# A change to a kernel

A Trainium2 kernel in raw Bass. Each change is traced through the code before it is run; then its result is given, and at the end why.

## The inputs

The reference program's inputs, by name, type and shape:

~~~text
L0_attn_x: float32 [16, 256, 128]
L0_attn_W_attn: float32 [128, 384]
L0_attn_b_attn: float32 [384]
L0_attn_W_proj: float32 [128, 128]
L0_attn_b_proj: float32 [128]
L0_attn_bias_table: float32 [32, 16]
L0_ffn_base_w: float32 [128, 128]
L0_ffn_base_b: float32 [128]
L0_ffn_lora_A: float32 [128, 8]
L0_ffn_lora_B: float32 [8, 8, 128]
L0_ffn_router_w: float32 [8, 128]
L0_ffn_router_b: float32 [8]
L1_attn_Wq: float32 [512, 128]
L1_attn_Wk: float32 [512, 128]
L1_attn_Wv: float32 [1024, 128]
L1_attn_Wg: float32 [1024, 128]
L1_attn_Wo: float32 [128, 1024]
L1_attn_gn_weight: float32 [1024]
L1_attn_gn_bias: float32 [1024]
L1_ffn_router_w: float32 [16, 128]
L1_ffn_bias: float32 [16]
L1_ffn_gate_w: float32 [16, 128, 128]
L1_ffn_up_w: float32 [16, 128, 128]
L1_ffn_down_w: float32 [16, 128, 128]
L1_ffn_sh_gate_w: float32 [128, 256]
L1_ffn_sh_up_w: float32 [128, 256]
L1_ffn_sh_down_w: float32 [256, 128]
~~~

## The kernel

This version passes the check below. Parts that the changes do not touch are left out, as marked.

~~~python
from contextlib import ExitStack
import concourse.bass as bass
from concourse import mybir
P = 128
F32 = mybir.dt.float32
F32R = mybir.dt.float32r
BF16 = mybir.dt.bfloat16
ALU = mybir.AluOpType
ACT = mybir.ActivationFunctionType
AX = mybir.AxisListType
BATCHES, T, C = 16, 256, 128
TILES = BATCHES * T // P
LN_EPS = 1e-5
GROUP = 4
GROUPS = TILES // GROUP
GT = GROUP * P
# ... lines 17 to 36 left out
def new_sem(nc, used, name):
    used.append(nc.alloc_semaphore(name=name))
# ... lines 39 to 59 left out
def ffn_lora_phase(nc, tag, banks, used, x_res, ident, neg_half, w, background, x_first=None, x_rest=None, split=None):
    U = 4
    with ExitStack() as ctx:
        def sb(name, shape, dt=F32):
            return ctx.enter_context(nc.sbuf_tensor(f"{tag}_{name}", shape, dt))
        bank = bank_taker(banks)
# ... lines 66 to 83 left out
        ps_t = bank([P, 2, GT])
# ... lines 85 to 155 left out
                        gate[:, p, j, :].unsqueeze(2).to_broadcast([P, LORA_E, LORA_R]),
                        mid[:, p, j, :].unsqueeze(1).to_broadcast([P, LORA_E, LORA_R]), ALU.mult)
                last.then_inc(om_ready, 1)
            def residual(it, u):
                dve.wait_ge(y_ready, count(it, u))
                xg = x_group(it, u).rearrange("p j c -> p (j c)")
                dve.scalar_tensor_tensor(xg, ps_y[:, u % 2, :], 0.5, xg, ALU.mult, ALU.add).then_inc(x_updated, 1)
            software_pipeline(dve, GROUPS // U, U, [
                (3, normalise), (2, router_shift), (4, layernorm), (2, gates), (0, residual)])
        @block.gpsimd
        def _(pool):
            def inverse_std(it, u):
                pool.wait_ge(aggr_done, count(it, u))
                pool.nop(nofuse=True)
                pool.tensor_scalar(var_eps[:, u % 2, :], mv[:, u % 2, :, 1], LN_EPS, None, ALU.add).then_inc(eps_added, 1)
                pool.wait_ge(eps_added, count(it, u))
                pool.tensor_tensor(rstd[:, u % 2, :], var_eps[:, u % 2, :], neg_half[:, 0:GROUP], ALU.pow).then_inc(rstd_done, 1)
            software_pipeline(pool, GROUPS // U, U, [
                (4, inverse_std)] + beside(pool, 1))
        @block.tensor
        def _(pe):
            def transpose_x(it, u):
                pe.wait_ge(xn_ready, count(it, u))
                wait_free(pe, xnT_ready, count(it, u, 2))
                for j in range(GROUP):
                    last = pe.transpose(ps_t[:, u % 2, j * P:(j + 1) * P], xn[:, u % 2, j, :], ident[:, :])
                last.then_inc(xn_transposed, 1)
            def router_and_mid(it, u):
                pe.wait_ge(xnT_ready, count(it, u))
                wait_free(pe, shifted_ready, count(it, u, 1))
                for j in range(GROUP):
                    last = pe.matmul(ps_small[:, j, :], xnT[:, u % 4, j * P:(j + 1) * P], w["router_a"], start=True, stop=True)
                last.then_inc(small_ready, 1)
            def transpose_om(it, u):
                pe.wait_ge(om_ready, count(it, u))
                wait_free(pe, omT_ready, count(it, u, 2))
                for j in range(GROUP):
                    last = pe.transpose(ps_o[:, u % 2, j * P:(j + 1) * P], om[:, u % 2, j, :], ident[:, :])
                last.then_inc(om_transposed, 1)
            def project(it, u):
                pe.wait_ge(omT_ready, count(it, u))
                wait_free(pe, x_updated, count(it, u, 2))
                for j in range(GROUP):
                    y = ps_y[:, u % 2, j * P:(j + 1) * P]
                    pe.matmul(y, xnT[:, u % 4, j * P:(j + 1) * P], w["base_T"], start=True, stop=False)
                    last = pe.matmul(y, omT[:, u % 2, j * P:(j + 1) * P], w["lora_rows"], start=False, stop=True)
                last.then_inc(y_ready, 1)
            pe.wait_ge(ones_ready, 2)
            software_pipeline(pe, GROUPS // U, U, [
                (3, transpose_x), (1, transpose_om), (3, router_and_mid), (1, project)])
        @block.scalar
        def _(act):
            def copy_xT(it, u):
                act.wait_ge(xn_transposed, count(it, u))
                wait_free(act, y_ready, count(it, u, 4))
                act.copy(xnT[:, u % 4, :], ps_t[:, u % 2, :]).then_inc(xnT_ready, 1)
            def exponent(it, u):
                act.wait_ge(shifted_ready, count(it, u))
                act.activation(expd[:, u % 2], shifted[:, u % 2], ACT.Exp).then_inc(exp_ready, 1)
            def copy_omT(it, u):
                act.wait_ge(om_transposed, count(it, u))
                wait_free(act, y_ready, count(it, u, 2))
                act.copy(omT[:, u % 2, :], ps_o[:, u % 2, :]).then_inc(omT_ready, 1)
            software_pipeline(act, GROUPS // U, U, [
                (2, exponent), (3, copy_xT), (1, copy_omT)] + beside(act, 0))
MOE_E, MOE_G, MOE_K = 16, 4, 4
MOE_EPG = MOE_E // MOE_G
MOE_F = 128
MOE_SHARED = 2
MOE_SCALE = 2.5
PAD, PICKED, PICKED_BELOW = -3.0e38, -3.3e38, -3.2e38
PAIRS_OF_GROUPS = ((0, 1), (0, 2), (0, 3), (1, 2), (1, 3), (2, 3))
CLASSES = len(PAIRS_OF_GROUPS)
TOKENS = TILES * P
BLOCKS = (TOKENS + CLASSES * (P - 1)) // P
CLASS_ROWS = TOKENS
SLOT_ROWS = (CLASSES - 1) * CLASS_ROWS + BLOCKS * P
# ... lines 233 to 239 stand in the diff
    f = np.float32
    steps = np.arange(CLASSES - 1)
    above = np.tile(P * np.arange(TILES, dtype=f)[None], (CLASSES, 1))
    upto = (np.arange(CLASSES)[None] <= steps[:, None]).astype(f)
    block = np.tile(np.arange(BLOCKS, dtype=f)[:, None], (1, CLASSES - 1))
    pairs = np.array(PAIRS_OF_GROUPS, dtype=f) * f(HALF)
    coef = np.stack([np.zeros(CLASSES - 1, f), np.diff(pairs[:, 0]), np.diff(pairs[:, 1])])
    base = np.stack([P * np.arange(BLOCKS, dtype=f), np.full(BLOCKS, pairs[0, 0]), np.full(BLOCKS, pairs[0, 1])])
    pad = np.zeros((P, ROW), f)
    pad.view(np.int32)[:, ROW_TOKEN] = TOKENS + np.arange(P)
    region = np.tile((CLASS_ROWS * np.arange(CLASSES, dtype=f))[None], (P, 1))
    rank = np.concatenate([np.triu(np.ones((P, P), f), 1), np.ones((P, P), f)], axis=1)
    return dict(moe_above=above.reshape(1, -1), moe_upto=upto.reshape(1, -1), moe_block=block.reshape(1, -1),
                moe_coef=coef.reshape(1, -1), moe_base=base.reshape(1, -1), moe_pad=pad, moe_region=region, moe_rank=rank)
MOE_TABLES = {"above": [1, CLASSES, TILES], "upto": [1, CLASSES - 1, CLASSES], "block": [1, BLOCKS, CLASSES - 1],
              "coef": [1, 3, CLASSES - 1], "base": [1, 3, BLOCKS], "region": [P, CLASSES]}
def moe_phase(nc, tag, banks, used, x_res, ident, neg_half, w, slots, y_rows, background, split=None, finish=None):
    with ExitStack() as ctx:
        def sb(name, shape, dt=F32):
            return ctx.enter_context(nc.sbuf_tensor(f"{tag}_{name}", shape, dt))
        block_table = sb("block_table", [1, 3, BLOCKS], mybir.dt.int32)
        moe_route(nc, tag, banks, used, x_res, ident, neg_half, w, slots, block_table, background)
        moe_blocks(nc, tag, banks, used, x_res, ident, w, slots, y_rows, block_table, split, finish)
def moe_route(nc, tag, banks, used, x_res, ident, neg_half, w, slots, block_table, background):
    I32 = mybir.dt.int32
    with ExitStack() as ctx:
        def sb(name, shape, dt=F32):
            return ctx.enter_context(nc.sbuf_tensor(f"{tag}_{name}", shape, dt))
        bank = bank_taker(banks)
        def sem(name):
            return new_sem(nc, used, f"{tag}_{name}")
        SG = SEG * MOE_G
        stats = sb("stats", [P, TILES, 6])
        mv = sb("mv", [P, TILES, 2])
        var_eps = sb("var_eps", [P, TILES])
        rstd = sb("rstd", [P, TILES])
        shift = sb("shift", [P, TILES])
        rows = sb("rows", [P, TILES, ROW])
        x_hi = sb("x_hi", [P, GROUPS, GT], F32R)
        x_lo = sb("x_lo", [P, GROUPS, GT], F32R)
        silu_l = sb("silu_l", [P, SEG, MOE_E])
        tanh_l = sb("tanh_l", [P, SEG, MOE_E])
        inv_l = sb("inv_l", [P, SEG, MOE_E])
        not_low = sb("not_low", [P, SEG, MOE_E])
        score = sb("score", [P, SEG, MOE_E])
        biased = sb("biased", [P, SEG, MOE_E])
        pair_max = sb("pair_max", [P, SG, 2])
        pair_min = sb("pair_min", [P, SG, 2])
        first = sb("first", [P, SG])
        low_max = sb("low_max", [P, SG])
        high_min = sb("high_min", [P, SG])
        second = sb("second", [P, SG])
        group_score = sb("group_score", [P, SEG, MOE_G])
        above = sb("above", [P, SG, MOE_G])
        tied = sb("tied", [P, SG, MOE_G])
        rank = sb("rank", [P, SG])
        kept = sb("kept", [P, SG])
        kept_minus = sb("kept_minus", [P, SG])
        kept_score = sb("kept_score", [P, SEG, MOE_E])
        masked = sb("masked", [P, SEG, MOE_E + MOE_K])
        top8 = sb("top8", [P, SEG, 8])
        wanted = sb("wanted", [P, SEG, 8])
        replaced = sb("replaced", [P, SEG, MOE_E + MOE_K])
        picked = sb("picked", [P, SEG, MOE_E])
        total = sb("total", [P, SEG])
        total_eps = sb("total_eps", [P, SEG])
        inv = sb("inv", [P, SEG])
        inv_scaled = sb("inv_scaled", [P, SEG])
        combine = sb("combine", [P, SEG, MOE_E])
        hot = sb("hot", [P, TILES, CLASSES], BF16)
        first_of = sb("first_of", [P, SEG, MOE_G])
        second_of = sb("second_of", [P, SEG, MOE_G])
        row_of = sb("row_of", [P, SEG, CLASSES])
        row_picked = sb("row_picked", [P, SEG, CLASSES])
        row_f = sb("row_f", [P, SEG])
        row_i = sb("row_i", [P, TILES], I32)
        counts = sb("counts", [1, CLASSES])
        above_count = sb("above_count", [1, CLASSES, TILES])
        blocks_of = sb("blocks_of", [1, CLASSES])
        upto_of = sb("upto_of", [1, CLASSES - 1, CLASSES])
        upto_sum = sb("upto_sum", [1, CLASSES - 1])
        step = sb("step", [1, BLOCKS, CLASSES - 1])
        coef = sb("coef", [1, 3, CLASSES - 1])
        jumps = sb("jumps", [1, BLOCKS, CLASSES - 1])
        jump_sum = sb("jump_sum", [1, 3, BLOCKS])
        gated = sb("gated", [P, 2, MOE_SHARED * MOE_F])
        actT = sb("actT", [P, 2, MOE_SHARED * MOE_F])
        ps_t, ps_lr, ps_hu = bank([P, 2, GT]), bank([P, 2, 512]), bank([P, 2, 512])
# ... lines 328 to 338 stand in the diff
        x_hi_ready, x_split, score_ready = sem("x_hi_ready"), sem("x_split"), sem("score_ready")
        routed, logitT_ready, logits_transposed = sem("routed"), sem("logitT_ready"), sem("logits_transposed")
        topk_step, hot_ready, ranked = sem("topk_step"), sem("hot_ready"), sem("ranked")
        route_step, rows_ready, scattered = sem("route_step"), sem("rows_ready"), sem("scattered")
        table_step = sem("table_step")
        hu_ready, gated_ready, act_ready, act_transposed = sem("hu_ready"), sem("gated_ready"), sem("act_ready"), sem("act_transposed")
        actT_ready, down_done, shared_added = sem("actT_ready"), sem("down_done"), sem("shared_added")
        block = ctx.enter_context(nc.Block())
        def wait_free(engine, semaphore, value):
            if value > 0:
                engine.wait_ge(semaphore, value)
        def x_group(g):
            return x_res[:, g * GROUP:(g + 1) * GROUP, :]
        @block.sync
        def _(sync):
            background(sync)
        @block.vector
        def _(dve):
            dve.memset(masked[:, :, MOE_E:], PAD).then_inc(pads_set, 1)
            dve.memset(wanted[:, :, MOE_K:], PAD).then_inc(pads_set, 1)
            dve.memset(first_of[:, :, MOE_G - 1:], 0.0).then_inc(pads_set, 1)
            def layernorm(g):
                for j in range(g * GROUP, (g + 1) * GROUP):
                    last = dve.bn_stats(stats[:, j, :], x_res[:, j, :])
                last.then_inc(stats_done, 1)
                dve.wait_ge(stats_done, g + 1)
                dve.nop(nofuse=True)
                for j in range(g * GROUP, (g + 1) * GROUP):
                    last = dve.bn_aggr(mv[:, j, :], stats[:, j, :])
                last.then_inc(aggr_done, 1)
            def shift_of(g):
                at = slice(g * GROUP, (g + 1) * GROUP)
                dve.wait_ge(rstd_done, g + 1)
                dve.scalar_tensor_tensor(shift[:, at], mv[:, at, 0], -1.0, rstd[:, at], ALU.mult, ALU.mult).then_inc(shift_done, 1)
            def split_x(g):
                dve.wait_ge(x_hi_ready, g + 1)
                dve.tensor_tensor(x_lo[:, g, :], ps_t[:, g % 2, :], x_hi[:, g, :].bitcast(F32), ALU.subtract).then_inc(x_split, 1)
            def topk_ops(s):
                per_token = [P, SG, MOE_G]
                s4 = biased[:, :, :].rearrange("p j (g e) -> p (j g) e", e=MOE_EPG)
                gs = group_score[:, :, :]
                def others(dst):
                    return dst[:, :, :].rearrange("p (j g) h -> p j g h", g=MOE_G)
                def compare(dst, op):
                    shape = [P, SEG, MOE_G, MOE_G]
                    return dve.tensor_tensor(others(dst), gs.unsqueeze(2).to_broadcast(shape),
                                             gs.unsqueeze(3).to_broadcast(shape), op)
                k4 = kept_score[:, :, :].rearrange("p j (g e) -> p (j g) e", e=MOE_EPG)
                m4 = masked[:, :, 0:MOE_E].rearrange("p j (g e) -> p j g e", e=MOE_EPG)
                j4 = [P, SEG, MOE_G, MOE_EPG]
                def by_group(tensor):
                    return tensor[:, :, :].rearrange("p (j g) h -> p j (g h)", g=MOE_G)
                return [
                    lambda: dve.tensor_scalar(not_low[:, :, :], ps_logit(s), -1.0, None, ALU.is_ge),
                    lambda: dve.reciprocal(inv_l[:, :, :], ps_logit(s)),
                    lambda: dve.tensor_tensor(score[:, :, :], silu_l[:, :, :], inv_l[:, :, :], ALU.mult),
                    lambda: dve.tensor_scalar(tanh_l[:, :, :], tanh_l[:, :, :], 0.5, 0.5, ALU.mult, ALU.add),
                    lambda: [dve.nop(nofuse=True), dve.copy_predicated(score[:, :, :], not_low[:, :, :].bitcast(I32), tanh_l[:, :, :])],
                    lambda: dve.tensor_tensor(biased[:, :, :], score[:, :, :], w["bias"][:, :].unsqueeze(1).to_broadcast([P, SEG, MOE_E]), ALU.add),
                    lambda: dve.tensor_tensor(pair_max[:, :, :], s4[:, :, 0:4:2], s4[:, :, 1:4:2], ALU.max),
                    lambda: dve.tensor_tensor(pair_min[:, :, :], s4[:, :, 0:4:2], s4[:, :, 1:4:2], ALU.min),
                    lambda: dve.tensor_tensor(first[:, :], pair_max[:, :, 0], pair_max[:, :, 1], ALU.max),
                    lambda: dve.tensor_tensor(high_min[:, :], pair_max[:, :, 0], pair_max[:, :, 1], ALU.min),
                    lambda: dve.tensor_tensor(low_max[:, :], pair_min[:, :, 0], pair_min[:, :, 1], ALU.max),
                    lambda: dve.tensor_tensor(second[:, :], high_min[:, :], low_max[:, :], ALU.max),
                    lambda: dve.tensor_tensor(gs.rearrange("p j g -> p (j g)"), first[:, :], second[:, :], ALU.add),
                    lambda: compare(above, ALU.is_gt),
                    lambda: compare(tied, ALU.is_equal),
                    lambda: dve.tensor_tensor(by_group(tied), by_group(tied),
                                              w["before"][:, :].unsqueeze(1).to_broadcast([P, SEG, MOE_G * MOE_G]), ALU.mult),
                    lambda: dve.tensor_tensor(above[:, :, :], above[:, :, :], tied[:, :, :], ALU.add),
                    lambda: dve.tensor_reduce(rank[:, :], above[:, :, :], AX.X, ALU.add),
                    lambda: dve.tensor_scalar(kept[:, :], rank[:, :], 2.0, None, ALU.is_lt),
                    lambda: dve.tensor_scalar(kept_minus[:, :], kept[:, :], 1.0, None, ALU.subtract),
                    lambda: dve.tensor_tensor(k4, s4, kept[:, :].unsqueeze(2).to_broadcast(per_token), ALU.mult),
                    lambda: dve.tensor_tensor(
                        m4, kept_score[:, :, :].rearrange("p j (g e) -> p j g e", e=MOE_EPG),
# ... lines 416 to 420 left out
                    lambda: dve.tensor_scalar(picked[:, :, :], replaced[:, :, 0:MOE_E], PICKED_BELOW, None, ALU.is_lt),
# ... lines 422 to 426 left out
                    lambda: dve.tensor_tensor(combine[:, :, :], picked[:, :, :],
                                              inv_scaled[:, :].unsqueeze(2).to_broadcast([P, SEG, MOE_E]), ALU.mult),
                ]
            TOPK = 32
            def topk(s, lo, hi):
                ops = topk_ops(s)
                assert len(ops) == TOPK
                if lo == 0:
                    dve.wait_ge(score_ready, s + 1)
                    if s == 0:
                        dve.wait_ge(pads_set, 3)
                for i in range(lo, min(hi, TOPK)):
                    if i > 0:
                        dve.wait_ge(topk_step, s * TOPK + i)
                    last = ops[i]()
                    if isinstance(last, list):
                        last = last[-1]
                    last.then_inc(topk_step, 1)
            def classes(s):
                k = kept[:, :].rearrange("p (j g) -> p j g", g=MOE_G)
                at = slice(s * SEG, (s + 1) * SEG)
                dve.wait_ge(topk_step, (s + 1) * TOPK)
# ... lines 449 to 453 left out
            def weights_of_row(s):
                k = kept[:, :].rearrange("p (j g) -> p j g", g=MOE_G)
                at = slice(s * SEG, (s + 1) * SEG)
                pairs = [P, SEG, MOE_G, MOE_EPG]
                def spread(dst):
                    return dst[:, :, :].rearrange("p j (g e) -> p j g e", e=MOE_EPG)
                def over_groups(src):
                    return src[:, :, :].rearrange("p j (g e) -> p j e g", e=MOE_EPG)
                dve.tensor_copy(first_of[:, :, 0:1], k[:, :, 0:1])
                dve.tensor_tensor(first_of[:, :, 1:2], k[:, :, 1:2], k[:, :, 0:1], ALU.is_gt)
                dve.tensor_copy(first_of[:, :, 2:3], hot[:, at, 5:6]).then_inc(route_step, 1)
                dve.wait_ge(route_step, s * ROUTE + 1)
                dve.tensor_tensor(second_of[:, :, :], k, first_of[:, :, :], ALU.subtract).then_inc(route_step, 1)
                dve.tensor_tensor(spread(inv_l), spread(combine), first_of[:, :, :].unsqueeze(3).to_broadcast(pairs), ALU.mult).then_inc(route_step, 1)
                dve.wait_ge(route_step, s * ROUTE + 2)
                dve.tensor_tensor(spread(not_low), spread(combine), second_of[:, :, :].unsqueeze(3).to_broadcast(pairs), ALU.mult).then_inc(route_step, 1)
                dve.wait_ge(route_step, s * ROUTE + 3)
                dve.tensor_reduce(rows[:, at, ROW_C:ROW_C + MOE_EPG], over_groups(inv_l), AX.X, ALU.add).then_inc(route_step, 1)
                dve.wait_ge(route_step, s * ROUTE + 4)
                dve.tensor_reduce(rows[:, at, ROW_C + MOE_EPG:ROW_TOKEN], over_groups(not_low), AX.X, ALU.add).then_inc(route_step, 1)
            def row_numbers(s):
                at = slice(s * SEG, (s + 1) * SEG)
                shape = [P, SEG, CLASSES]
                dve.wait_ge(ranked, s + 1)
                dve.tensor_tensor(row_of[:, :, :], ps_rank(s).rearrange("p (j c) -> p j c", c=CLASSES),
                                  w["region"][:, :].unsqueeze(1).to_broadcast(shape), ALU.add).then_inc(route_step, 1)
                dve.wait_ge(route_step, s * ROUTE + 7)
                dve.tensor_tensor(row_picked[:, :, :], row_of[:, :, :], hot[:, at, :], ALU.mult).then_inc(route_step, 1)
                dve.wait_ge(route_step, s * ROUTE + 8)
                dve.tensor_reduce(row_f[:, :], row_picked[:, :, :], AX.X, ALU.add).then_inc(route_step, 1)
                dve.wait_ge(route_step, s * ROUTE + 9)
                dve.tensor_copy(row_i[:, at], row_f[:, :]).then_inc(route_step, 1)
                dve.wait_ge(route_step, s * ROUTE + 10)
                dve.nop(nofuse=True).then_inc(rows_ready, 1)
            def fill_block_table():
                steps = [1, BLOCKS, CLASSES - 1]
                dve.tensor_reduce(counts[:, :], ps_total[0:1].rearrange("p (t c) -> p c t", c=CLASSES), AX.X, ALU.add).then_inc(table_step, 1)
                dve.wait_ge(table_step, 1)
                dve.tensor_tensor(above_count[:, :, :], counts[:, :].unsqueeze(2).to_broadcast([1, CLASSES, TILES]), w["above"][:, :, :], ALU.is_gt).then_inc(table_step, 1)
                dve.wait_ge(table_step, 2)
                dve.tensor_reduce(blocks_of[:, :], above_count[:, :, :], AX.X, ALU.add).then_inc(table_step, 1)
                dve.tensor_copy(coef[:, :, :], w["coef"][:, :, :]).then_inc(table_step, 1)
                dve.wait_ge(table_step, 4)
                dve.tensor_tensor(upto_of[:, :, :], blocks_of[:, :].unsqueeze(1).to_broadcast([1, CLASSES - 1, CLASSES]), w["upto"][:, :, :], ALU.mult).then_inc(table_step, 1)
                dve.tensor_scalar(coef[:, 0, :], blocks_of[:, 0:CLASSES - 1], -float(P), float(CLASS_ROWS), ALU.mult, ALU.add).then_inc(table_step, 1)
                dve.wait_ge(table_step, 6)
                dve.tensor_reduce(upto_sum[:, :], upto_of[:, :, :], AX.X, ALU.add).then_inc(table_step, 1)
                dve.wait_ge(table_step, 7)
                dve.tensor_tensor(step[:, :, :], w["block"][:, :, :], upto_sum[:, :].unsqueeze(1).to_broadcast(steps), ALU.is_ge).then_inc(table_step, 1)
                dve.wait_ge(table_step, 8)
                for i in range(3):
                    dve.tensor_tensor(jumps[:, :, :], step[:, :, :], coef[:, i, :].unsqueeze(1).to_broadcast(steps), ALU.mult).then_inc(table_step, 1)
                    dve.wait_ge(table_step, 9 + 2 * i)
                    dve.tensor_reduce(jump_sum[:, i, :], jumps[:, :, :], AX.X, ALU.add).then_inc(table_step, 1)
                    dve.wait_ge(table_step, 10 + 2 * i)
                dve.tensor_tensor(block_table[:, :, :], jump_sum[:, :, :], w["base"][:, :, :], ALU.add)
            def multiply(t):
                dve.wait_ge(gated_ready, t + 1)
                dve.tensor_tensor(gated[:, t % 2, :], ps_hu[:, t % 2, 256:512], gated[:, t % 2, :], ALU.mult).then_inc(act_ready, 1)
            def add_shared(g):
                dve.wait_ge(down_done, (g + 1) * GROUP)
                dve.wait_ge(xn_ready, g + 1)
                xg = x_group(g).rearrange("p j c -> p (j c)")
                dve.scalar_tensor_tensor(xg, ps_y[:, :], 0.5, xg, ALU.mult, ALU.add).then_inc(shared_added, 1)
            def shared(lo, hi):
                for t in range(lo, hi):
                    multiply(t)
                    if t % GROUP == 2 and t > GROUP:
                        add_shared(t // GROUP - 1)
            layernorm(0)
            for g in range(GROUPS):
                if g + 1 < GROUPS:
                    layernorm(g + 1)
                shift_of(g)
                if g >= 2:
                    split_x(g - 2)
            split_x(GROUPS - 2)
# ... lines 531 to 538 stand in the diff
                weights_of_row(s)
                shared(done, done + 1)
                row_numbers(s)
                shared(done + 1, done + 2)
                done += 2
            fill_block_table()
            shared(done, TILES)
            add_shared(GROUPS - 1)
        @block.gpsimd
        def _(pool):
            pool.iota(rows[:, :, ROW_TOKEN:ROW_TOKEN + 1].bitcast(I32), [[P, TILES], [0, 1]], base=0, channel_multiplier=1).then_inc(tokens_ready, 1)
            pool.memset(rows[:, :, ROW_TOKEN + 1:], 0.0).then_inc(tokens_ready, 1)
            def inverse_std(g):
                at = slice(g * GROUP, (g + 1) * GROUP)
                pool.wait_ge(aggr_done, g + 1)
                pool.nop(nofuse=True)
                pool.tensor_scalar(var_eps[:, at], mv[:, at, 1], LN_EPS, None, ALU.add).then_inc(eps_added, 1)
                pool.wait_ge(eps_added, g + 1)
                pool.tensor_tensor(rstd[:, at], var_eps[:, at], neg_half[:, 0:GROUP], ALU.pow).then_inc(rstd_done, 1)
            def scatter(t):
                pool.indirect_dma_start(slots, bass.IndirectOffsetOnAxis(row_i[:, t:t + 1], 0), rows[:, t, :], None).then_inc(scattered, 16)
            for g in range(GROUPS):
                inverse_std(g)
            pool.wait_ge(tokens_ready, 2)
            pool.wait_ge(w["slots_filled"], w["slots_filled_at"])
            for s in range(SEGS):
                pool.wait_ge(rows_ready, s + 1)
                pool.wait_ge(xn_ready, (s + 1) * SEG // GROUP)
                for t in range(s * SEG, (s + 1) * SEG):
                    scatter(t)
            pool.wait_ge(scattered, TILES * 16)
        @block.scalar
        def _(act):
            def normalise(g):
                act.wait_ge(shift_done, g + 1)
                for j in range(g * GROUP, (g + 1) * GROUP):
                    last = act.activation(rows[:, j, 0:C], x_res[:, j, :], ACT.Identity, bias=shift[:, j:j + 1], scale=rstd[:, j:j + 1])
                last.then_inc(xn_ready, 1)
            def copy_x_hi(g):
                act.wait_ge(xn_transposed, g + 1)
                act.copy(x_hi[:, g, :], ps_t[:, g % 2, :]).then_inc(x_hi_ready, 1)
            def copy_logitT(g):
                act.wait_ge(routed, g + 1)
                wait_free(act, logits_transposed, g - 1)
                act.copy(logitT[g % 2], ps_hu[0:MOE_E, g % 2, :]).then_inc(logitT_ready, 1)
            def sigmoid(s):
                act.wait_ge(logits_transposed, (s + 1) * SEG // GROUP)
                wait_free(act, topk_step, (s - 1) * 32 + 5)
                act.activation(silu_l[:, :, :], ps_logit(s), ACT.Silu)
                act.activation(tanh_l[:, :, :], ps_logit(s), ACT.Tanh, scale=0.5).then_inc(score_ready, 1)
            def silu(t):
                act.wait_ge(hu_ready, t + 1)
                wait_free(act, act_transposed, t - 1)
                act.activation(gated[:, t % 2, :], ps_hu[:, t % 2, 0:256], ACT.Silu).then_inc(gated_ready, 1)
            def copy_actT(t):
                act.wait_ge(act_transposed, t + 1)
                wait_free(act, down_done, t - 1)
                act.copy(actT[:, t % 2, :], ps_a[:, 0:256]).then_inc(actT_ready, 1)
            def shared(lo, hi):
                for t in range(lo, hi):
                    silu(t)
                    if t > 0:
                        copy_actT(t - 1)
            normalise(0)
            for g in range(GROUPS):
                if g + 1 < GROUPS:
                    normalise(g + 1)
                copy_x_hi(g)
# ... lines 607 to 616 stand in the diff
            def transpose_x(g):
                pe.wait_ge(xn_ready, g + 1)
                wait_free(pe, x_split, g - 1)
                for j in range(GROUP):
                    last = pe.transpose(ps_t[:, g % 2, j * P:(j + 1) * P], rows[:, g * GROUP + j, 0:C], ident[:, :])
                last.then_inc(xn_transposed, 1)
            def router(g):
                r_hi, r_lo = w["router"]
                out = ps_hu[0:MOE_E, g % 2, :]
                pe.wait_ge(x_split, g + 1)
                wait_free(pe, logitT_ready, g - 1)
                pe.matmul(out, r_hi, x_hi[:, g, :], start=True, stop=False)
                pe.matmul(out, r_hi, x_lo[:, g, :], start=False, stop=False)
                pe.matmul(out, r_lo, x_hi[:, g, :], start=False, stop=True).then_inc(routed, 1)
            def transpose_logits(g):
                s = g * GROUP // SEG
                pe.wait_ge(logitT_ready, g + 1)
                for j in range(GROUP):
                    last = pe.transpose(ps_logit(s)[:, (g * GROUP + j) % SEG, :], logitT[g % 2][:, j * P:(j + 1) * P], ident[0:MOE_E, 0:MOE_E])
                last.then_inc(logits_transposed, 1)
            def rank_tokens(s):
                width, flat_hot = SEG * CLASSES, hot[:, :, :].rearrange("p t c -> p (t c)")
                before, ones = w["rank"][:, 0:P], w["rank"][:, P:]
                at, most = s * width, (s + 1) * SEG - 1
                out = ps_rank(s)
                pe.wait_ge(hot_ready, s + 1)
                pe.matmul(out, before, flat_hot[:, at:at + width], start=True, stop=False, skip_group_check=True)
                for back in range(1, most + 1):
                    first = max(at, back * CLASSES)
                    last = pe.matmul(out[:, first - at:], ones, flat_hot[:, first - back * CLASSES:at + width - back * CLASSES],
                                     start=False, stop=(back == most), skip_group_check=True)
                if s == SEGS - 1:
                    last = pe.matmul(ps_total, ones, flat_hot, start=True, stop=True)
                last.then_inc(ranked, 1)
            def gate_up(t):
                hi, lo = (part[:, t // GROUP, t % GROUP * P:(t % GROUP + 1) * P] for part in (x_hi, x_lo))
                w_hi, w_lo = (part[:, :] for part in w["shared_up"])
                wait_free(pe, act_ready, t - 1)
                out = ps_hu[:, t % 2, :]
                pe.matmul(out, hi, w_hi, start=True, stop=False)
                pe.matmul(out, hi, w_lo, start=False, stop=False)
                pe.matmul(out, lo, w_hi, start=False, stop=True).then_inc(hu_ready, 1)
            def transpose_act(t):
                pe.wait_ge(act_ready, t + 1)
                wait_free(pe, actT_ready, t)
                for e in range(MOE_SHARED):
                    last = pe.transpose(ps_a[:, e * P:(e + 1) * P], gated[:, t % 2, e * P:(e + 1) * P], ident[:, :])
                last.then_inc(act_transposed, 1)
            def down(t):
                j = t % GROUP
                pe.wait_ge(actT_ready, t + 1)
                if j == 0:
                    wait_free(pe, shared_added, t // GROUP)
                for e in range(MOE_SHARED):
                    last = pe.matmul(ps_y[:, j * P:(j + 1) * P], actT[:, t % 2, e * P:(e + 1) * P], w["shared_down"][:, e * P:(e + 1) * P],
                                     start=(e == 0), stop=(e == MOE_SHARED - 1))
                last.then_inc(down_done, 1)
            def shared(lo, hi):
                for t in range(lo, hi):
                    gate_up(t)
                    if t >= 1:
                        transpose_act(t - 1)
                    if t >= 2:
                        down(t - 2)
            transpose_x(0)
            for g in range(GROUPS):
                if g + 1 < GROUPS:
                    transpose_x(g + 1)
                router(g)
# ... lines 686 to 696 stand in the diff
def moe_blocks(nc, tag, banks, used, x_res, ident, w, slots, y_rows, block_table, split, finish):
    I32 = mybir.dt.int32
    UNITS = 2 * BLOCKS
    RB, RY = 4, 3
    with ExitStack() as ctx:
        def sb(name, shape, dt=F32):
            return ctx.enter_context(nc.sbuf_tensor(f"{tag}_{name}", shape, dt))
        bank = bank_taker(banks)
        def sem(name):
            return new_sem(nc, used, f"{tag}_{name}")
        taken = sb("taken", [P, RB, ROW])
        x_hi = sb("block_x_hi", [P, 2, P], F32R)
        x_lo = sb("block_x_lo", [P, 2, P], F32R)
        gated = sb("block_gated", [P, 2, HALF])
        act_f = sb("block_act", [P, 2, HALF])
        actT = sb("block_actT", [P, 2, HALF])
        y = sb("block_y", [P, RY, C])
        back = sb("back", [P, TILES, C])
        ps_h, ps_u, ps_a = bank([P, 2, 512]), bank([P, 2, 512]), bank([P, 2, 512])
        ps_x, ps_y = bank([P, 512])[:, 0:P], bank([P, 512])[:, 0:C]
        taken_ready = [sem(f"taken_ready{i}") for i in range(RB)]
        y_scattered = [sem(f"y_scattered{i}") for i in range(RY)]
        back_ready = [sem(f"back_ready{g}") for g in range(GROUPS)]
        x_transposed, x_hi_ready, x_split = sem("block_transposed"), sem("block_hi_ready"), sem("block_split")
        h_ready, u_ready, gated_ready, act_ready = sem("block_h_ready"), sem("block_u_ready"), sem("block_gated_ready"), sem("block_act_ready")
        act_transposed, actT_by_act, actT_by_dve = sem("block_act_transposed"), sem("actT_by_act"), sem("actT_by_dve")
        down_done, y_copied, x_updated = sem("block_down_done"), sem("y_copied"), sem("x_updated")
        block = ctx.enter_context(nc.Block())
        def wait_free(engine, semaphore, value):
            if value > 0:
                engine.wait_ge(semaphore, value)
        def scatters(r):
            return len(range(r, BLOCKS, RY))
        @block.sync
        def _(sync):
            for b in range(BLOCKS):
                start = sync.value_load(block_table[0:1, 0, b:b + 1], min_val=0, max_val=SLOT_ROWS - P)
                if b >= RB:
                    sync.wait_ge(y_scattered[(b - RB) % RY], 16 * ((b - RB) // RY + 1))
                sync.dma_start(taken[:, b % RB, :], slots[bass.ds(start, P), :]).then_inc(taken_ready[b % RB], 16)
            for r in range(RY):
                sync.wait_ge(y_scattered[r], 16 * scatters(r))
            of_tiles = y_rows[0:TOKENS, :].rearrange("(t p) c -> p t c", p=P)
            for g in range(GROUPS):
                at = slice(g * GROUP, (g + 1) * GROUP)
                sync.dma_start(back[:, at, :], of_tiles[:, at, :]).then_inc(back_ready[g], 16)
            if finish:
                finish(sync, x_updated)
        @block.vector
        def _(dve):
            def split_x(b):
                dve.wait_ge(x_hi_ready, b + 1)
                dve.tensor_tensor(x_lo[:, b % 2, :], ps_x, x_hi[:, b % 2, :].bitcast(F32), ALU.subtract).then_inc(x_split, 1)
            def multiply(k):
                b, i = k // 2, k % 2
                dve.wait_ge(gated_ready, k + 1)
                dve.wait_ge(u_ready, k + 1)
                wait_free(dve, act_transposed, k - 1)
                for e in range(MOE_EPG):
                    at = slice(e * MOE_F, (e + 1) * MOE_F)
                    column = ROW_C + i * MOE_EPG + e
                    last = dve.scalar_tensor_tensor(act_f[:, i, at], ps_u[:, i, at], taken[:, b % RB, column:column + 1], gated[:, i, at],
                                                    ALU.mult, ALU.mult)
                last.then_inc(act_ready, 1)
            def copy_actT(k):
                dve.wait_ge(act_transposed, k + 1)
                wait_free(dve, down_done, k - 1)
                dve.tensor_copy(actT[:, 1, :], ps_a[:, 1, :]).then_inc(actT_by_dve, 1)
            split_x(0)
            for k in range(UNITS + 1):
                if k % 2 == 1 and k // 2 + 1 < BLOCKS:
                    split_x(k // 2 + 1)
                if k < UNITS:
                    multiply(k)
                if k >= 2 and k % 2 == 0:
                    copy_actT(k - 1)
            for g in range(GROUPS):
# ... lines 774 to 788 left out
        def _(act):
# ... lines 790 to 797 left out
            def copy_actT(k):
                act.wait_ge(act_transposed, k + 1)
                wait_free(act, down_done, k - 1)
                act.copy(actT[:, 0, :], ps_a[:, 0, :]).then_inc(actT_by_act, 1)
# ... lines 802 to 818 left out
        def _(pe):
# ... lines 820 to 833 left out
            def transpose_act(k):
# ... lines 835 to 837 left out
                for e in range(MOE_EPG):
                    last = pe.transpose(ps_a[:, i, e * P:(e + 1) * P], act_f[:, i, e * P:(e + 1) * P], ident[:, :])
# ... lines 840 to 877 left out
        bank = bank_taker(banks)
# ... lines 879 to 1178 left out
def flip_bias(nc, banks, used, w, weights_loaded, spread):
    hi_done = new_sem(nc, used, "bias_hi_done")
    ps = bank_taker(banks)([P, 8, 512])
    flipped, done, done_v = (new_sem(nc, used, f"bias_{n}") for n in ("flipped", "done", "done_v"))
    chunks = HEADS * T // 512
    rows, out = flat(w["reversed_rows"]), flat(w["rel_bias"])
    with nc.Block() as block:
        @block.scalar
        def _(act):
# ... lines 1188 to 1190 left out
            for n in range(0, chunks, 2):
                act.wait_ge(flipped, n + 1)
                act.copy(out[:, n * 512:(n + 1) * 512], ps[:, n, :]).then_inc(done, 1)
# ... lines 1194 to 1211 left out
def retention_phase(nc, tag, banks, used, x_res, ident, neg_half, w):
# ... lines 1213 to 1215 left out
    with ExitStack() as ctx:
        def sb(name, shape, dt=F32):
            return ctx.enter_context(nc.sbuf_tensor(f"{tag}_{name}", shape, dt))
        bank = bank_taker(banks)
# ... lines 1220 to 1241 left out
        ps_a, ps_b, ps_s = bank([P, 512]), bank([P, 512]), bank([P, 2, 512])
# ... lines 1243 to 1372 left out
        def _(act):
# ... lines 1374 to 1377 left out
            def copy_plain(it, k):
                act.wait_ge(qk_projected, pair(it, k))
                wait_free(act, turned_ready, pair(it, k, 2))
                act.copy(twins[:, k % 2, 0].rearrange("p i t -> p (i t)"), ps_a[:, :]).then_inc(plain_ready, 1)
# ... lines 1382 to 1387 left out
            def silu_gate(it, k):
                act.wait_ge(gate_projected, pair(it, k))
                wait_free(act, z_ready, pair(it, k, GATES))
                act.activation(gate[:, k % GATES].rearrange("p i t -> p (i t)"), ps_a[:, :], ACT.Silu).then_inc(gate_ready, 1)
# ... lines 1392 to 1410 left out
        def _(pe):
# ... lines 1412 to 1424 left out
            def project_qk(it, k):
# ... lines 1426 to 1431 left out
                for i in range(2):
                    last = three_pass(ps_a[:, i * T:(i + 1) * T], weights(i * RET_H * RET_D + n * P, P), (x_hi[:, p, :], x_lo[:, p, :]))
# ... lines 1434 to 1442 left out
            def project_gate(it, k):
# ... lines 1444 to 1447 left out
                for i in range(2):
                    column = 2 * RET_H * RET_D + RET_H * RET_V + (2 * n + i) * RET_V
                    last = three_pass(ps_a[:, i * T:(i + 1) * T], weights(column, RET_V), (x_hi[:, p, :], x_lo[:, p, :]))
# ... lines 1451 to 1517 left out
        at = slice(i * width, (i + 1) * width)
# ... lines 1519 to 1521 left out
        at = slice(i * width, (i + 1) * width)
# ... lines 1523 to 1530 left out
MOE_COLUMNS = 2 * (MOE_E + MOE_SHARED) * MOE_F
MOE_ROUTED = MOE_E * MOE_F
MOE_PARTS, RET_PARTS = 4, 16
def build(nc, d, out):
    with ExitStack() as ctx:
# ... lines 1536 to 1539 left out
        banks = ctx.enter_context(nc.psum_tensor("banks", [P, 8, 512], F32))
        x_res = sb("x_res", [P, TILES, C])
# ... lines 1542 to 1548 left out
        router, router_hi, router_lo = sb("router", [P, MOE_E]), sb("router_hi", [P, MOE_E], F32R), sb("router_lo", [P, MOE_E], F32R)
        moe_bias = sb("moe_bias", [P, MOE_E])
        before = sb("before", [P, MOE_G * MOE_G])
# ... lines 1552 to 1571 left out
        fills = [(at, min(at + TILES, SLOT_ROWS // P)) for at in range(0, SLOT_ROWS // P, TILES)]
# ... lines 1573 to 1667 left out
def kernel(**inputs):
# ... lines 1669 to 1673 left out
    host = {
        "x": arr("L0_attn_x").reshape(TILES * P, C),
# ... lines 1676 to 1708 left out
    out = nc.dram_tensor("out", [TILES * P, C], F32, kind="ExternalOutput").ap()
# ... lines 1710 to 1715 left out
~~~

## The check

Each version is built for the chip and then run in the instruction-level simulator with its race detector on. The run must end, and the outputs must be finite and agree with the reference within bounds. A version can fail by a data race, a semaphore race, a deadlock, NaN or inf, wrong values, a read of memory that it has not written, or a refusal by the build. The simulator fills memory that was never written with NaN and refuses most reads of bytes that still belong to an earlier tile.

## Change 1, to the kernel above

~~~diff
--- before.py
+++ after.py
@@ -233,7 +233,7 @@
 ROW = 144
 ROW_C, ROW_TOKEN = C, C + 2 * MOE_EPG
 HALF = MOE_EPG * MOE_F
-SEGS = 2
+SEGS = 4
 SEG = TILES // SEGS
 def moe_tables():
     import numpy as np
@@ -328,11 +328,12 @@
         ps_a, ps_y = bank([P, 512]), bank([P, GT])
         logitT = [t[0:MOE_E].rearrange("p a b -> p (a b)") for t in (gated, actT)]
         def ps_logit(s):
-            return ps_lr[:, s, 0:SEG * MOE_E].rearrange("p (j e) -> p j e", e=MOE_E)
+            at = s // 2 * SEG * MOE_E
+            return ps_lr[:, s % 2, at:at + SEG * MOE_E].rearrange("p (j e) -> p j e", e=MOE_E)
         def ps_rank(s):
-            at = SEG * MOE_E
-            return ps_lr[:, s, at:at + SEG * CLASSES]
-        ps_total = ps_lr[:, SEGS - 1, 0:TILES * CLASSES]
+            at = SEGS // 2 * SEG * MOE_E + s // 2 * SEG * CLASSES
+            return ps_lr[:, s % 2, at:at + SEG * CLASSES]
+        ps_total = ps_a[:, 256:256 + TILES * CLASSES]
         pads_set, tokens_ready = sem("pads_set"), sem("tokens_ready")
         stats_done, aggr_done, eps_added, rstd_done = sem("stats_done"), sem("aggr_done"), sem("eps_added"), sem("rstd_done")
         shift_done, xn_ready, xn_transposed = sem("shift_done"), sem("xn_ready"), sem("xn_transposed")
@@ -531,8 +532,8 @@
             split_x(GROUPS - 1)
             done = 0
             for s in range(SEGS):
-                for i in range(0, TOPK, 4):
-                    topk(s, i, i + 4)
+                for i in range(0, TOPK, 8):
+                    topk(s, i, i + 8)
                     shared(done, done + 1)
                     done += 1
                 classes(s)
@@ -607,10 +608,12 @@
                 if g >= 1:
                     copy_logitT(g - 1)
             copy_logitT(GROUPS - 1)
-            sigmoid(0)
-            shared(0, 4)
-            sigmoid(1)
-            shared(4, TILES)
+            done = 0
+            for s in range(SEGS):
+                sigmoid(s)
+                shared(done, 6 * s + 2)
+                done = 6 * s + 2
+            shared(done, TILES)
             copy_actT(TILES - 1)
         @block.tensor
         def _(pe):
@@ -686,11 +689,12 @@
                 if g >= 1:
                     transpose_logits(g - 1)
             transpose_logits(GROUPS - 1)
-            shared(0, 9)
-            rank_tokens(0)
-            shared(9, 19)
-            rank_tokens(1)
-            shared(19, TILES)
+            done = 0
+            for s in range(SEGS):
+                shared(done, 6 * s + 5)
+                rank_tokens(s)
+                done = 6 * s + 5
+            shared(done, TILES)
             transpose_act(TILES - 1)
             down(TILES - 2)
             down(TILES - 1)
~~~

### Trace

1. The hunks in order.
 - `SEGS` goes from 2 to 4. TILES is 32, so SEG is 8 and SG is 32, and every [P, SEG, ...] buffer halves.
 - `ps_logit` and `ps_rank` now put two segments in each bank of `ps_lr`. `ps_total` moves from `ps_lr` to columns 256 to 447 of `ps_a`.
 - The VectorE loop runs `topk` in chunks of 8, so one segment covers 6 tiles.
 - The ScalarE loop runs `sigmoid(s)` and then `shared` up to 6s+2.
 - The TensorE loop runs `shared` up to 6s+5 and then `rank_tokens(s)`.

2. Columns of `ps_lr`. `ps_logit` takes 0:128 for s=0,1 and 128:256 for s=2,3. `ps_rank` starts at 2*8*16 = 256, giving 256:304 and 304:352. Nothing overlaps and each range lies in one 512-column bank. `ps_total` is 32*6 = 192 columns, ending at 448 of 512. `transpose_act` fills `ps_a[:, 0:256]`, so the bytes are disjoint.

3. Are the rank matmuls indexed correctly? For s=3, `at`=144 and `most`=31. At back=31, `first`=186, so `out[:, 42:]` is 6 columns and the moving slice is `flat_hot[:, 0:6]`. For s=0, back=1 gives `out[:, 6:]` and `flat_hot[:, 0:42]`. Both match. The first matmul covers all 48 columns with `start=True`. It clears that bank's written-bits, but the logits sharing the bank are finished single writes that nothing accumulates on.

4. Can PE write logits into a bank that ACT is reading? `transpose_logits(g)` uses s = g//2. Groups 0,1,4,5 go to bank 0 and 2,3,6,7 to bank 1. `sigmoid(0)` follows `copy_logitT(7)`, which waits for `logits_transposed` 6, so bank 0 is complete. `sigmoid(1)` waits only for 4, but it follows `silu(1)`, which waits for `hu_ready` 2. That increment comes from `gate_up(1)`, after all logit transposes on PE. The Trainium skill states that matmuls complete in program order there, so bank 1 is complete too.

5. Can `rank_tokens(0)` write bank 0 while `sigmoid(2)` reads it? `sigmoid(2)` follows `silu(7)`, hence `gate_up(7)`, which PE issues after `rank_tokens(0)`. Likewise `sigmoid(3)` follows `silu(13)`, and `gate_up(13)` is after `rank_tokens(1)`, which comes after tile 10. What of VectorE reading `ps_rank(0)` against `sigmoid(2)`? The latter waits for `topk_step` 37, reached after `row_numbers(0)` has closed its `route_step` waits. `sigmoid(3)` waits for 69, after `row_numbers(1)`. `rank_tokens(2)` needs `hot_ready` 3, after `topk(2)` has read its logits. `ps_lr` holds.

6. Is there a circular wait? First segment: PE finishes `gate_up(4)`, `transpose_act(3)` and `down(2)`. These need multiplies 0 to 3, which VectorE runs between the four chunks before `classes(0)`. `sigmoid(1)` needs `topk_step` 5, met in the first chunk. Then `multiply(4)` uses `gate_up(4)`, and `row_numbers(0)` finds `ranked` 1.
 Segment 1: `down(8)` waits for `shared_added` 2, which comes from `add_shared(1)` after `multiply(10)`. That stands before `row_numbers(1)` and needs only `gate_up(10)` and `down(7)`, both earlier on PE.
 Last segment: multiplies 18 to 21 precede `classes(3)`. `down(20)` waits for `shared_added` 5 from `add_shared(4)` after `multiply(22)`, before `row_numbers(3)`, with `gate_up(22)` and `down(19)` already issued. Every wait can be met.

7. Counts and aliases. `scatter` waits for `xn_ready` 2(s+1), matching 8 tiles per segment. The chunks 0,8,16,24 cover TOPK=32. Multiplies total 4*6 = 24, then `shared(24, 32)`. ScalarE `shared` runs 0:2, 2:8, 8:14, 14:20, 20:32; PE runs 0:5, 5:11, 11:17, 17:23, 23:32. No tile is skipped. `logitT` aliases `gated` and `actT`, whose first new writes follow `hu_ready` 1, after the logit transposes. The unseen lines of `classes` touch `hot` and `kept`; they are not needed for the verdict.

8. Who else uses the bank of `ps_total`? `ps_a = bank([P, 512])` is one bank. PE writes it by `transpose_act`, ACT reads it by `act.copy(actT[:, t % 2, :], ps_a[:, 0:256])`, and now PE writes columns 256:448 and VectorE reads them in `fill_block_table`. The Trainium skill's PSUM page says that two engines on one bank and quadrant collide even at disjoint columns, and that ordering must be by bank rather than address.

9. PE write against ACT read. `rank_tokens(3)` follows `transpose_act(21)` and `down(20)`. `down(20)` waits for `actT_ready` 21, which is `copy_actT(20)`. `copy_actT(21)` reads `ps_a` once `act_transposed` reaches 22, and the `ps_total` matmul has no wait for `actT_ready` 22. Its only wait is `hot_ready` 4. Does another chain order it? `shared_added` 5 implies `silu(22)`, but `copy_actT(21)` comes after that on ACT. So the pair is unordered, though the 32 rank matmuls ahead of the total make overlap in time uncertain.

10. VectorE read against PE write. VectorE ends segment 3 with `row_numbers(3)`, then `multiply(23)`, then the `tensor_reduce` of `ps_total[0:1]`. `multiply(23)` raises `act_ready` to 24. PE, after `rank_tokens(3)`, issues `gate_up(23)`, `transpose_act(22)`, `down(21)`, `gate_up(24)`, then `transpose_act(23)`. The last waits for `act_ready` 24 and `actT_ready` 23. Neither waits for the reduce, whose increment goes to `table_step`, on which no printed PE or ACT line waits. So the semaphore that frees PE to write `ps_a` fires just as VectorE begins reading that bank. Partition 0 lies in a quadrant the transposes write.

11. ACT against VectorE in the same place. `copy_actT(22)` and `copy_actT(23)` read `ps_a` with no wait involving the reduce either. The old `ps_total` sat in `ps_lr[:, 1]`, where no printed line of PE or ACT touched the bank after `rank_tokens(1)`. The move gives up that isolation.

12. Weighing. Indexing, semaphore counts and queue progress hold, and the values would be right because the columns are disjoint. The unordered `ps_a` bank accesses remain: PE total against the ACT copy, and the VectorE reduce against PE transposes and ACT copies. The reduce against `transpose_act(23)` is the tightest, since the transpose waits for the increment of `multiply(23)`, which the reduce follows directly on VectorE. The forecast is a race report for a PSUM bank conflict on `ps_a`.

Verdict before the run: it fails with a data race (chance of passing: 9 in 100).

### Result

The version failed with a data race.

~~~text
PsumBankConflict: PSUM bank conflict (core 0): PE WRITE(banks) and the earlier Activation READ(banks) both use PSUM bank 6, partitions 0-31, and nothing orders them: the earlier instruction is Activation instruction #794 and engine PE is only synchronized with Activation instructions through #793.
Prior Instruction I-6073 : ACT TensorCopy wait:S[moe1_down_done]>=20 out=[dt.float32@moe1_actT_set+256:[[512, 128], [1, 256]]] in=[dt.float32@banks_set+3072:[[4096, 128], [1, 256]]]  update:S[moe1_actT_ready]++1
Current Instruction I-6586 :  PE Matmult out=[dt.float32@banks_set+3328:[[4096, 128], [1, 192]]] in=[dt.bfloat16@moe1_hot_set:[[192, 128], [1, 192]], dt.bfloat16@moe_rank_set+128:[[256, 128], [1, 128]]] start_tensor_calc=True stop_tensor_calc=True tile_size=(128, 128) tile_position=(0, 0)  update:S[moe1_ranked]++1
~~~

## Trying a fix

Step 9 found it: PE's `ps_total` matmul writes PSUM bank 6 while Activation #794, the `ps_a` copy, is unordered; PE is synchronized only through #793. `ps_total` needs a bank quiet after `hot_ready` 4. Bank 1 of `ps_lr` also removes the pairs of steps 10 and 11.

~~~diff
--- before.py
+++ after.py
@@ -334,5 +334,5 @@
             at = SEGS // 2 * SEG * MOE_E + s // 2 * SEG * CLASSES
             return ps_lr[:, s % 2, at:at + SEG * CLASSES]
-        ps_total = ps_a[:, 256:256 + TILES * CLASSES]
+        ps_total = ps_lr[:, (SEGS - 1) % 2, 0:TILES * CLASSES]
         pads_set, tokens_ready = sem("pads_set"), sem("tokens_ready")
         stats_done, aggr_done, eps_added, rstd_done = sem("stats_done"), sem("aggr_done"), sem("eps_added"), sem("rstd_done")
~~~

The 192 columns overwrite logits of segments 1 and 3, whose ScalarE and VectorE reads precede `hot_ready` 4. The last ranks, at 304:352, lose only written-bits, and `ranked` 4 rises after the total. VectorE alone touches that bank afterwards. Four segments stay. The risk is an ordering fault later in the program that the first error hid; the printed waits show none, so a pass is likely. Chance of passing: 92 in 100.

The patched version passed the check.

The pass confirms that the `ps_a` conflict is gone and that no ordering fault it hid shows. The patched version was not run on a chip. The patch cures the fault, adds no wait and gives up only the new place of `ps_total`; four segments stay. That the logit reads precede `hot_ready` 4 rests on left-out lines of `classes`. Waits around the total and the reduce could mend it instead, but they would order the engines more than this patch does.

## Why change 1 failed

The deciding rule, in the message and on the Trainium skill's PSUM page, is that bank and quadrant count, not columns. Before the change `ps_total` sat in `ps_lr[:, SEGS - 1]`, where ACT's last read, `sigmoid(1)`, precedes `silu(4)`. A chip would be harmed if the accesses overlap: the page gives `PSUM_COLLISION` and wrong data for the reader.

The trace in hindsight. Step 9 decided it. Steps 10 and 11 named further pairs, the VectorE reduce of `ps_total` against `transpose_act(23)` and the ACT copies. The message does not show these, but the code leaves them unordered, and the patched version lacks them because `ps_total` leaves `ps_a`. The pass also settles, for the simulator, the places of the logits and ranks in `ps_lr` and the queue order of steps 2 to 6, which it keeps. Steps 5 and 9 use `hot_ready`, whose increment falls in left-out lines of `classes`.

To carry over. When a PSUM result moves into spare columns of a bank still in use, check that every access by another engine to that bank and quadrant is ordered with it, even where the columns are disjoint.
